# Setup path of the decay, ln_w and b1 vectors split into an early decay part and a later ln_w/b1 part (loads, PE transposes, PSUM placement, DVE copies)

A Trainium2 kernel in raw Bass, reviewed for correctness before it was run.

## The reference

~~~python
import numpy as np
import jax
import jax.numpy as jnp
def _softmax(x, axis=-1):
    return jax.nn.softmax(x, axis=axis)
def _gelu(x):
    return jax.nn.gelu(x, approximate=True)
def _silu(x):
    return jax.nn.silu(x)
def _sigmoid(x):
    return jax.nn.sigmoid(x)
def _layernorm(x, axis=-1, eps=1e-05):
    m = jnp.mean(x, axis=axis, keepdims=True)
    v = jnp.var(x, axis=axis, keepdims=True)
    return (x - m) / jnp.sqrt(v + eps)
def _scatter_add(tgt, idx, src, axis=0):
    return tgt.at[idx].add(src)
def _segment_sum(src, seg, n):
    return jax.ops.segment_sum(src, seg, n)
kernel_name = 'mk_seq_postln_d1_jaxref_r4_cb6094'
def setup_inputs(seed: int=0):
    np.random.seed(seed)
    _w = jnp.asarray
    def _L0_attn_setup():
        import jax, jax.numpy as jnp
        import numpy as np
        B, T, D = (4, 1024, 256)
        def _rmsnorm(y, w):
            return y * jax.lax.rsqrt(jnp.mean(y * y, axis=-1, keepdims=True) + 1e-06) * w
        key = jax.random.key(seed)
        ks = jax.random.split(key, 6)
        std = np.sqrt(2.0 / D).astype(np.float32)
        return {'x': jax.random.normal(ks[0], (B, T, D), dtype=jnp.float32), 'Wr': jax.random.normal(ks[1], (D, D), dtype=jnp.float32) * std, 'Wk': jax.random.normal(ks[2], (D, D), dtype=jnp.float32) * std, 'Wv': jax.random.normal(ks[3], (D, D), dtype=jnp.float32) * std, 'Wo': jax.random.normal(ks[4], (D, D), dtype=jnp.float32) * std, 'decay': jnp.ones((D,), dtype=jnp.float32) * 0.99, 'ln_w': jnp.ones((D,), dtype=jnp.float32)}
    _L0_attn_in = _L0_attn_setup()
    def _L0_ffn_setup():
        import jax, jax.numpy as jnp
        import numpy as np
        def _binarize(w):
            alpha = jax.lax.stop_gradient(jnp.mean(jnp.abs(w), axis=1, keepdims=True))
            bw = alpha * jnp.sign(w)
            return w + jax.lax.stop_gradient(bw - w)
        key = jax.random.key(seed)
        k1, k2, k3, k4, k5 = jax.random.split(key, 5)
        D, H = (256, 1024)
        x = jax.random.normal(k1, (64, 196, D), dtype=jnp.float32)
        w1 = jax.random.normal(k2, (H, D), dtype=jnp.float32) * 0.02
        b1 = jax.random.normal(k3, (H,), dtype=jnp.float32) * 0.02
        w2 = jax.random.normal(k4, (D, H), dtype=jnp.float32) * 0.02
        b2 = jax.random.normal(k5, (D,), dtype=jnp.float32) * 0.02
        return {'x': x, 'w1': w1, 'b1': b1, 'w2': w2, 'b2': b2}
    _L0_ffn_in = _L0_ffn_setup()
    _d = {'L0_attn_x': _L0_attn_in['x'], 'L0_attn_Wr': _L0_attn_in['Wr'], 'L0_attn_Wk': _L0_attn_in['Wk'], 'L0_attn_Wv': _L0_attn_in['Wv'], 'L0_attn_Wo': _L0_attn_in['Wo'], 'L0_attn_decay': _L0_attn_in['decay'], 'L0_attn_ln_w': _L0_attn_in['ln_w'], 'L0_ffn_w1': _L0_ffn_in['w1'], 'L0_ffn_b1': _L0_ffn_in['b1'], 'L0_ffn_w2': _L0_ffn_in['w2'], 'L0_ffn_b2': _L0_ffn_in['b2']}
    _x0 = _d['L0_attn_x']
    _d['L0_attn_x'] = jax.random.normal(jax.random.fold_in(jax.random.key(seed), 1), (8, 2048, 256), dtype=_x0.dtype)
    del _x0
    return _d
def reference(L0_attn_x, L0_attn_Wr, L0_attn_Wk, L0_attn_Wv, L0_attn_Wo, L0_attn_decay, L0_attn_ln_w, L0_ffn_w1, L0_ffn_b1, L0_ffn_w2, L0_ffn_b2):
    def _L0_attn_ref(x, Wr, Wk, Wv, Wo, decay, ln_w):
        import jax, jax.numpy as jnp
        import numpy as np
        B, T, D = (4, 1024, 256)
        def _rmsnorm(y, w):
            return y * jax.lax.rsqrt(jnp.mean(y * y, axis=-1, keepdims=True) + 1e-06) * w
        Bsz, Tlen, Dm = x.shape
        r = jax.nn.sigmoid(jnp.einsum('btd,ed->bte', x, Wr))
        k = jnp.einsum('btd,ed->bte', x, Wk)
        v = jnp.einsum('btd,ed->bte', x, Wv)
        dec = jax.nn.sigmoid(decay)
        log_decay = jnp.log(jnp.clip(dec, 1e-07))
        t = jnp.arange(Tlen, dtype=x.dtype)[:, None]
        scale = jnp.exp(t * log_decay[None, :])
        kv = k * v
        cum = jnp.cumsum(kv / jnp.clip(scale, 1e-10)[None], axis=1)
        state = cum * scale[None]
        y = _rmsnorm(r * state, ln_w)
        return jnp.einsum('btd,ed->bte', y, Wo)
    def _L0_ffn_ref(x, w1, b1, w2, b2):
        import jax, jax.numpy as jnp
        import numpy as np
        def _binarize(w):
            alpha = jax.lax.stop_gradient(jnp.mean(jnp.abs(w), axis=1, keepdims=True))
            bw = alpha * jnp.sign(w)
            return w + jax.lax.stop_gradient(bw - w)
        bw1 = _binarize(w1)
        h = jnp.einsum('bsd,hd->bsh', x, bw1) + b1
        h = jax.nn.gelu(h, approximate=False)
        bw2 = _binarize(w2)
        out = jnp.einsum('bsh,dh->bsd', h, bw2) + b2
        return out
    x = L0_attn_x
    x = _layernorm(x + _L0_attn_ref(x, L0_attn_Wr, L0_attn_Wk, L0_attn_Wv, L0_attn_Wo, L0_attn_decay, L0_attn_ln_w), axis=-1)
    x = _layernorm(x + _L0_ffn_ref(x, L0_ffn_w1, L0_ffn_b1, L0_ffn_w2, L0_ffn_b2), axis=-1)
    return x
_drawn_inputs = setup_inputs
def setup_inputs(seed=0):
    import zlib
    import numpy as np
    out = dict(_drawn_inputs(seed))
    spreads = {'L0_attn_decay': (0.9900000095367432, 0.2), 'L0_attn_ln_w': (1.0, 0.2)}
    factors = {'L0_ffn_b1': 8.0, 'L0_ffn_b2': 2.923}
    for name, (base, spread) in spreads.items():
        noise = np.random.default_rng([zlib.crc32(name.encode()), seed]).standard_normal(out[name].shape)
        drawn = base * np.exp(spread * noise) if base else spread * noise
        out[name] = jnp.asarray(drawn.astype(out[name].dtype))
    for name, factor in factors.items():
        out[name] = (out[name] * factor).astype(out[name].dtype)
    return out
~~~

## The kernel before

This version passed the check below.

Parts that the change does not touch are left out, as marked.

~~~python
import concourse.bass as bass
from concourse import mybir
from contextlib import ExitStack
P = 128
def postln_layer_kernel(nc, x, Wr, Wk, Wv, Wo, decay, ln_w, w1, b1, w2, b2, out):
    fp32, fp16, bf16 = mybir.dt.float32, mybir.dt.float16, mybir.dt.bfloat16
    ALU, ACT, AX = mybir.AluOpType, mybir.ActivationFunctionType, mybir.AxisListType
    B, T, D = x.shape
    H = w1.shape[0]
    CH = 512
    CPB = T // CH
    NCH = B * CPB
    TT = CH // P
    DC = D // P
    HC = H // P
    TOP = 16384.0
    X1S = 2048.0
    YTOP = 32768.0
    HTOP = 32768.0
    TINY_ROOT = 1e-15
    TINY = 1e-30
    EPS_RMS, EPS_LN = 1e-6, 1e-5
    CLIP_SCALE, LOG_CLIP = 1e-10, 23.025850929940457
    CLIP_DEC = 1e-7
# ... lines 25 to 27 left out
    with ctx:
        def sb(name, shape, dt=fp32):
            return ctx.enter_context(nc.sbuf_tensor(name, shape, dt))
        def sem(name):
            return ctx.enter_context(nc.semaphore(name))
        ident = sb("ident", [P, P])
        ones_col = sb("ones_col", [P, 1])
        quarters = sb("quarters", [P, TT])
# ... lines 36 to 41 left out
        wo_inv = sb("wo_inv", [P, 1])
        w1T = sb("w1T", [P, HC, DC, P], fp16)
        w2T = sb("w2T", [P, DC, HC, P], fp16)
        f1_scale = sb("f1_scale", [P, HC])
        b2_row = sb("b2_row", [P, TT, D])
        alpha2_row = sb("alpha2_row", [P, TT // 2, D])
        diag = sb("diag", [P, DC, P])
        fold = sb("fold", [P, TT, P // TT])
        quarter = sb("quarter", [P, TT, TT])
        y_part = sb("y_part", [P, TT, TT])
        ms_all = sb("ms_all", [P, TT, TT])
        x_sq = sb("x_sq", [P, TT, D], bf16)
        hid_scale = sb("hid_scale", [P, 1])
        decay_f = sb("decay_f", [P, DC, CH])
        clip_g = sb("clip_g", [P, DC, T])
        w_inv = sb("w_inv", [P, 3])
        proj_in = sb("proj_in", [P, 3, DC, D])
        wo_in = sb("wo_in", [P, DC, D])
        w1_in = sb("w1_in", [P, HC, D])
        w2_in = sb("w2_in", [P, DC, H])
        w1_sgn = sb("w1_sgn", [P, HC, D], fp16)
        w2_sgn = sb("w2_sgn", [P, DC, H], fp16)
        steps = sb("steps", [P, T])
        rows = sb("rows", [2 * DC + HC, P])
        rows_c = sb("rows_c", [P, 2 * DC + HC])
        lnw_c = rows_c[:, DC:2 * DC]
        b1c = rows_c[:, 2 * DC:2 * DC + HC]
        dec_c = sb("dec_c", [P, 2, DC])
        log_clip = sb("log_clip", [P, 1])
        w_max = sb("w_max", [P, 6])
        w_scl = sb("w_scl", [P, 6])
        lnw_scl = sb("lnw_scl", [P, DC])
        alpha1 = sb("alpha1", [P, HC])
        alpha2 = sb("alpha2", [P, DC])
        hid_bound = sb("hid_bound", [P, 2, HC])
        x_in = [sb(f"x_in{n}", [P, TT, D]) for n in range(CPB)]
        x_scl = sb("x_scl", [P, CPB, 5])
        x_root = sb("x_root", [P, 1])
        x_st = sb("x_st", [P, 2, TT, D], fp16)
        x_t = sb("x_t", [P, 2, TT, DC, P], fp16)
        x_hi, x_lo = x_t[:, 0], x_t[:, 1]
        r_tanh = sb("r_tanh", [P, DC, CH])
        k_sb = sb("k_sb", [P, DC, CH])
        kvg = sb("kvg", [P, DC, CH])
        state = [sb(f"state{n}", [P, DC, CH]) for n in range(2)]
        y = sb("y", [P, DC, CH])
        y_hi = sb("y_hi", [P, DC, CH], fp16)
# ... lines 89 to 118 left out
        z_shift = sb("z_shift", [P, TT])
        warm = sb("warm", [P, 1])
        neg_one = sb("neg_one", [P, 1])
        neg_half = sb("neg_half", [P, TT])
        halves = sb("halves", [P, 2])
        z_t = w1_in[:, 0:TT, :]
        y_second = x1_st[:, :, :, :].rearrange("p s tt d -> p (s tt d)").bitcast(fp32).rearrange(
            "p (c t) -> p c t", c=DC)
        ps_o = ctx.enter_context(nc.psum_tensor("ps_o", [P, 2, CH], fp32))
        ps_f = ctx.enter_context(nc.psum_tensor("ps_f", [P, 2, CH], fp32))
        ps_r = ctx.enter_context(nc.psum_tensor("ps_r", [P, 3, CH], fp32))
        ps_s = ctx.enter_context(nc.psum_tensor("ps_s", [P, CH], fp32))
        f1_bank = [ps_f[:, 0, :], ps_f[:, 1, :], ps_r[:, 2, :]]
        NF = len(f1_bank)
        proj_bank = [ps_o[:, 0, :], ps_o[:, 1, :], ps_f[:, 0, :]]
        o_tok = ps_o[:, :, :].rearrange("p a (b d) -> p (a b) d", d=D)
        z_bank = [t[:, n, 0:D] for t in (ps_o, ps_r) for n in range(2)]
        o_last = ps_r[:, 0:2, :].rearrange("p a (b d) -> p (a b) d", d=D)
        x_bank, x_split = [ps_r[:, 1:3, :], ps_o, ps_f], [(x_hi, x_lo), (x1_hi, x1_lo), (x_hi, x_lo)]
        ps_sums = ps_s[:, 0:TT * TT]
        ps_bounds = ps_s[:, TT * TT:TT * TT + DC + 1]
        bounds_16 = bounds[:, :].bitcast(bf16)[:, 1::2]
        ps_wmax = ps_s[:, TT * TT + DC + 1:TT * TT + DC + 7]
        ps_rows = ps_s[:, P // 2:P // 2 + 2 * DC + HC]
        ps_womax = ps_f[:, 0, 0:2]
        ps_arow = ps_s[:, CH - D:CH]
        w_max_16 = w_max[:, :].bitcast(bf16)[:, 1::2]
        s_proj_in = [sem(f"proj_in_s{n}") for n in range(3)]
        s_wo_in, s_w1_in, s_w2_in = (sem(n) for n in ("wo_in_s", "w1_in_s", "w2_in_s"))
        s_rows_in, s_rows_t, s_rows, s_b2_in = (sem(n) for n in ("rows_in_s", "rows_t_s", "rows_s", "b2_in_s"))
        s_zeroed, s_ident, s_const = sem("zeroed_s"), sem("ident_s"), sem("const_s")
        s_wmax, s_wsum = sem("wmax_s"), sem("wsum_s")
        s_setup_pe, s_setup_ev, s_setup_v, s_setup_a = (sem(n) for n in ("setup_pe", "setup_ev", "setup_v", "setup_a"))
        s_sgn, s_sgn2, s_ready = sem("sgn_s"), sem("sgn2_s"), sem("weights_ready_s")
        s_w1T, s_w2T = sem("w1T_s"), sem("w2T_s")
        s_winv, s_wscl, s_proj_hi, s_alpha = sem("winv_s"), sem("wscl_s"), sem("proj_hi_s"), sem("alpha_s")
        s_clip, s_exp, s_clip_pool = sem("clip_s"), sem("exp_s"), sem("clip_pool_s")
        s_alpha2 = sem("alpha2_s")
        s_lnw, s_wo_hi = sem("lnw_s"), sem("wo_hi_s")
        s_passed = [sem("passed_pool_s"), sem("passed_dve_s")]
        s_x_in = [sem(f"x_in_s{n}") for n in range(CPB)]
        s_xscl, s_xun = sem("xscl_s"), sem("xun_s")
        s_xtmp = sem("xtmp_s")
        s_tx, s_xh, s_xl, s_xt = sem("tx_s"), sem("xh_s"), sem("xl_s"), sem("xt_s")
        s_proj, s_r, s_kg, s_kvg = sem("proj_s"), sem("r_s"), sem("kg_s"), sem("kvg_s")
        s_scan, s_y, s_ysq, s_ysqs = sem("scan_s"), sem("y_s"), sem("ysq_s"), sem("ysqs_s")
        s_yq, s_yq2, s_yscl, s_yinv2, s_yh, s_yl = (sem(n) for n in (
# ... lines 166 to 185 left out
            eng.sem_inc(s_passed[eng is nc.vector], 1)
        def steps_of(eng, prologue, step):
            prologue()
            with eng.Fori(0, B - 1) as b:
                for j in range(CPB):
                    step(b * CPB + j, b, j, NCH)
            for j in range(CPB):
                step((B - 1) * CPB + j, B - 1, j, CPB - j)
        def flat(t):
            return t.rearrange("p tt dc t -> p tt (dc t)")
        def banks(t):
            return t.rearrange("p a (b d) -> p (a b) d", d=D)
        def tile_groups(left):
            n = HC // 2 if left > 2 else 1
            return [slice(h, h + n) for h in range(0, HC, n)]
        POOL_TILES = [[2, 3], [1, 3, 5, 6]]
        ACT_TILES = [[h for h in range(HC) if h not in tiles] for tiles in POOL_TILES]
        pairs = [slice(h, h + 2) for h in range(0, HC, 2)]
        block = ctx.enter_context(nc.Block())
        @block.sync
        def _(sp):
            def load(c, b, j):
                sp.dma_start(x_in[j][:, :, :], x_v[c]).then_inc(s_x_in[j], 16)
            for row, w in ((0, decay), (DC, ln_w), (2 * DC, b1)):
                n = HC if row == 2 * DC else DC
                sp.dma_start(rows[row:row + n, :], w.rearrange("(c p) -> c p", p=P)).then_inc(s_rows_in, 16)
            load(0, 0, 0)
            for n, w in enumerate((Wk, Wv, Wr)):
                sp.dma_start(proj_in[:, n], w.rearrange("(c p) d -> p c d", p=P)).then_inc(s_proj_in[n], 16)
            load(1, 0, 1)
            sp.dma_start(wo_in[:, :, :], Wo.rearrange("(c p) d -> p c d", p=P)).then_inc(s_wo_in, 16)
            sp.dma_start(w1_in[:, :, :], w1.rearrange("(c p) d -> p c d", p=P)).then_inc(s_w1_in, 16)
            sp.dma_start(w2_in[:, :, :], w2.rearrange("(c p) h -> p c h", p=P)).then_inc(s_w2_in, 16)
            load(2, 0, 2)
            for n in range(CPB):
                sp.sem_inc(s_stored[n], 16)
            sp.sem_inc(s_zout, TT)
            sp.sem_inc(s_xt, 16)
            sp.sem_inc(s_x1t, 16)
            sp.sem_inc(s_zadd, 1)
            sp.dma_start(b2_row[:, :, :], b2.rearrange("(o n d) -> o n d", o=1, n=1).to_broadcast(
                [P, TT, D])).then_inc(s_b2_in, 16)
            load(3, 0, 3)
            sp.wait_ge(s_sgn, 1)
            sp.dma_start(w1T[:, :, :, :].rearrange("p hc dc t -> p (hc dc) t"),
                         w1_sgn[:, :, :].rearrange("p hc d -> p (hc d)"), transpose=True).then_inc(s_w1T, 16)
            sp.wait_ge(s_sgn2, 1)
            sp.dma_start(w2T[:, :, :, :].rearrange("p dc hc t -> p (dc hc) t"),
                         w2_sgn[:, :, :].rearrange("p dc h -> p (dc h)"), transpose=True).then_inc(s_w2T, 16)
            def transpose(dst, src):
                return sp.dma_start(dst[:, :, :, :, :].rearrange("p s tt dc t -> p (s tt dc) t"),
                                    src[:, :, :, :].rearrange("p s tt d -> p (s tt d)"), transpose=True)
            def step(i, b, j, left):
                if left > 4:
                    sp.wait_ge(s_u, TT * i + TT)
                    load(i + 4, b + 1, j)
                if left > 2:
                    sp.wait_ge(s_x1l, i + 2)
                    sp.wait_ge(s_f1, HC * i + HC)
                    sp.sem_inc(s_issued, 1)
                    transpose(x1_t, x1_st).then_inc(s_x1t, 16)
                if left > 3:
                    sp.wait_ge(s_xl, i + 4)
                    sp.wait_ge(s_proj, 6 * i + 18)
                    sp.sem_inc(s_issued, 1)
                    transpose(x_t, x_st).then_inc(s_xt, 16)
                if left == 1:
                    for part in (slice(0, 2), slice(2, 3), slice(3, TT)):
                        if part.stop <= TT // 2:
                            sp.wait_ge(s_zout, TT * i + TT + part.stop)
                        else:
                            sp.wait_ge(s_zlast, part.stop - TT // 2)
                        sp.dma_start(out_v[i][:, part], res[j][:, part, :]).then_inc(s_stored[j], 16)
            steps_of(sp, lambda: None, step)
            for n in range(CPB):
                sp.wait_ge(s_stored[n], 16 + 16 * B + (32 if n == CPB - 1 else 0))
        @block.tensor
        def _(pe):
            def transposes(dst, src, c, tts=range(TT)):
                for tt in tts:
                    for dc in range(DC):
                        last = nc.tensor.transpose(banks(dst)[:, tt, dc * P:(dc + 1) * P],
                                                   src[:, tt, dc * P:(dc + 1) * P], ident[:, :])
                return last
            def TX(c, b, j, first=False, slot=0):
# ... lines 271 to 275 left out
            def R(c, first, looped=True, ecs=range(DC), slot=0, ms=range(3)):
# ... lines 277 to 281 left out
                for ec in ecs:
                    for m in ms:
# ... lines 284 to 296 left out
                        for w, xx in ((proj_hi, x_split[slot][0]), (proj_hi, x_split[slot][1]),
# ... lines 298 to 302 left out
                            for dc in range(DC):
                                last = nc.tensor.matmul(ps_r[:, m, :], w[:, m, dc, ec * P:(ec + 1) * P],
                                                        xx[:, :, dc, :], start=(n == 0), stop=(n == 3 * DC - 1))
                                n += 1
                        last.then_inc(s_proj, 1)
            def sum_rows(c):
                pe.wait_ge(s_ypart, c + 1)
                nc.tensor.matmul(ps_sums, fold[:, :, :].rearrange("p q t -> p (q t)"),
                                 y_part[:, :, :].rearrange("p tt q -> p (tt q)"), start=True,
                                 stop=True).then_inc(s_sums, 1)
            def O(c, k, last_chunk=False):
                dst = o_last if last_chunk else o_tok
                pe.wait_ge(s_yq, c + 1)
                if k == 0:
# ... lines 317 to 322 left out
                def high(tt):
                    for dc in range(DC):
                        for n, w in enumerate((wo_hi, wo_lo)):
                            nc.tensor.matmul(dst[:, tt, :], y_hi[:, dc, tt * P:(tt + 1) * P], w[:, dc, :],
                                             start=(dc == 0 and n == 0), stop=False)
                def low(tt):
                    for dc in range(DC):
                        last = nc.tensor.matmul(dst[:, tt, :], y_lo[:, dc, tt * P:(tt + 1) * P], wo_hi[:, dc, :],
                                                start=False, stop=(dc == DC - 1))
                    return last
# ... lines 333 to 343 left out
            def T1(c, j, first):
                if not first:
                    pe.wait_ge(s_gelu, HC * c)
                for tt in range(TT):
                    pe.wait_ge(s_x1, TT * c + tt + 1)
                    last = transposes(ps_f[:, :, :], res[j], c, (tt,))
                last.then_inc(s_t1, 1)
            def F1(c, left, tiles=range(HC), moved=False, gates=2, sums_of=None):
# ... lines 352 to 355 left out
                for hc in tiles:
# ... lines 357 to 366 left out
                    for dc in range(DC):
                        for n, xx in enumerate((x1_hi, x1_lo)):
                            last = nc.tensor.matmul(f1_bank[hc % NF], w1T[:, hc, dc, :],
                                                    xx[:, :, dc, :], start=(dc == 0 and n == 0),
                                                    stop=(dc == DC - 1 and n == 1))
# ... lines 372 to 375 left out
            def idle_products(bank, n):
                for _ in range(n):
                    nc.tensor.transpose(bank[:, 0:P], ident[:, :], ident[:, :])
            def sum_xbound(c):
                pe.wait_ge(s_xsq, c + 1)
                nc.tensor.matmul(ps_bounds[:, DC:DC + 1], ones_16[:, :], bounds_16[:, DC:DC + 1], start=True,
                                 stop=True).then_inc(s_xbounds, 1)
            def sum_bounds(c, left):
# ... lines 384 to 388 left out
                if left > 3:
                    pe.wait_ge(s_xtmp, c + 2)
                nc.tensor.matmul(ps_bounds[:, 0:n], ones_16[:, :], bounds_16[:, 0:n], start=True,
                                 stop=True).then_inc(s_bounds, 1)
            def sum_wmax(dst, m, n, maxima):
                pe.wait_ge(s_wmax, maxima)
                nc.tensor.matmul(dst, ones_16[:, :], w_max_16[:, m:m + n], start=True,
                                 stop=True).then_inc(s_wsum, 1)
            def F2(c, left, pieces):
                if 0 in pieces[0][0] and pieces[0][1].start == 0:
                    if left > 2:
                        pe.wait_ge(s_u, TT * c + 2 * TT)
                    else:
                        pe.wait_ge(s_zmul, 2 * c)
                for tiles, hcs in pieces:
                    for hc in hcs:
                        if tiles[0] == 0:
                            pe.wait_ge(s_hl, HC * c + hc + 1)
                        for tt in tiles:
                            for n, hh in enumerate((hid_hi, hid_lo)):
                                last = nc.tensor.matmul(o_tok[:, tt, :], hh[:, hc, tt * P:(tt + 1) * P],
                                                        w2T[:, :, hc, :], start=(hc == 0 and n == 0),
                                                        stop=(hc == HC - 1 and n == 1))
                    if tiles[-1] % 2:
                        last.then_inc(s_f2, 1)
            def F2_last(c):
                pe.wait_ge(s_zmul, 2 * c)
                def products(tt, hcs):
                    for hc in hcs:
                        pe.wait_ge(s_hl, HC * c + hc + 1)
                        for n, hh in enumerate((hid_hi, hid_lo)):
                            last = nc.tensor.matmul(z_bank[tt], hh[:, hc, tt * P:(tt + 1) * P], w2T[:, :, hc, :],
                                                    start=(hc == 0 and n == 0), stop=(hc == HC - 1 and n == 1))
                        if hc == HC - 1:
# ... lines 423 to 432 left out
                products(2, range(half - 1, HC))
                products(3, range(HC))
            def alpha2_to_row():
                pe.wait_ge(s_diag, 1)
                for dc in range(DC):
                    last = nc.tensor.matmul(ps_arow[:, dc * P:(dc + 1) * P], ones_sq[:, :], diag[:, dc, :],
                                            start=True, stop=True)
                last.then_inc(s_arow, 1)
            def proj_transposes(n):
                pe.wait_ge(s_proj_in[n], 16)
                for dc in range(DC):
                    for ec in range(DC):
                        last = nc.tensor.transpose(proj_bank[n][:, dc * D + ec * P:dc * D + (ec + 1) * P],
                                                   proj_in[:, n, ec, dc * P:(dc + 1) * P], ident[:, :])
                last.then_inc(s_setup_pe, 1)
            def wo_transposes():
                pe.wait_ge(s_wo_in, 16)
                for dc in range(DC):
                    for ec in range(DC):
                        last = nc.tensor.transpose(ps_f[:, 1, dc * D + ec * P:dc * D + (ec + 1) * P],
                                                   wo_in[:, ec, dc * P:(dc + 1) * P], ident[:, :])
                last.then_inc(s_setup_pe, 1)
            def prologue():
                n = 2 * DC + HC
                pe.wait_ge(s_ident, 1)
                idle_products(ps_f[:, 1, :], 5)
                pe.wait_ge(s_rows_in, 48)
                nc.tensor.transpose(ps_rows, rows[:, :], ident[0:n, 0:n]).then_inc(s_rows_t, 1)
                idle_products(ps_f[:, 1, :], 10)
                pe.wait_ge(s_x_in[0], 16)
                transposes(x_bank[0][:, 0:DC, :], x_in[0], 0, (0, 1, 2))
                sum_xbound(0)
                transposes(x_bank[0][:, 0:DC, :], x_in[0], 0, (3,)).then_inc(s_tx, 1)
                proj_transposes(0)
                pe.wait_ge(s_xtmp, 1)
                sum_wmax(ps_wmax[:, 0:1], 0, 1, 1)
                proj_transposes(1)
                pe.wait_ge(s_wscl, 1)
                sum_wmax(ps_wmax[:, 1:2], 1, 1, 2)
                proj_transposes(2)
                idle_products(ps_f[:, 1, :], TT)
                R(0, True, looped=False, ecs=(0,), ms=(0,))
                pe.wait_ge(s_wscl, 2)
                sum_wmax(ps_wmax[:, 2:3], 2, 1, 3)
                R(0, True, looped=False, ecs=(0,), ms=(1,))
                R(0, True, looped=False, ecs=(0,), ms=(2,))
                pe.wait_ge(s_wscl, 3)
                sum_xbound(1)
                wo_transposes()
                TX(1, 0, 1, True, slot=1)
                sum_wmax(ps_womax, 3, 2, 5)
                R(0, True, looped=False, ecs=(1,))
                R(1, False, looped=False, ecs=(0,), slot=1)
                sum_bounds(0, NCH)
                pe.wait_ge(s_setup_v, 2)
                TX(2, 0, 2, True, slot=2)
                R(1, False, looped=False, ecs=(1,), slot=1)
                O(0, 0)
                R(2, False, looped=False, ecs=(0,), slot=2)
                idle_products(ps_f[:, 1, :], 6)
                R(2, False, looped=False, ecs=(1,), slot=2, ms=range(2))
                T1(0, 0, True)
                R(2, False, looped=False, ecs=(1,), slot=2, ms=(2,))
# ... lines 496 to 503 left out
                pe.wait_ge(s_ms, 2)
                idle_products(ps_s, 8)
                pe.wait_ge(s_xtmp, 4)
                alpha2_to_row()
                pe.wait_ge(s_w2T, 16)
            def step(i, b, j, left):
# ... lines 510 to 512 left out
                elif left > 1:
                    F2(i, left, [((0, 2), range(0, HC))] + odd[:1])
                    T1(i + 1, (j + 1) % CPB, False)
                    F2(i, left, odd[1:])
                else:
                    F2_last(i)
                if left > 1:
                    F1(i + 1, left - 1, range(0, 2), left > 2)
                if left > 2:
                    pe.wait_ge(s_ms, i + 2)
                    sum_bounds(i + 2, left)
                    F1(i + 1, left - 1, range(2, 3), True)
                    mid = HC - 2 if left > 3 else HC // 2 + 1
                    F1(i + 1, left - 1, range(3, mid - 1), True)
                    F1(i + 1, left - 1, range(mid - 1, mid), True, sums_of=i + 2)
# ... lines 528 to 535 left out
        def _(act):
# ... lines 537 to 564 left out
            def x1h(c, nth):
                act.wait_ge(s_t1, nth)
                nc.scalar.activation(flat(x1_hi), banks(ps_f[:, :, :]), ACT.Copy, scale=X1S).then_inc(s_x1h, 1)
            def gelu(c, tiles=range(HC)):
                for hc in tiles:
# ... lines 570 to 573 left out
            def xsq(c, b, j, looped=False):
                act.wait_ge(s_x_in[j], 16 * b + 16)
                if looped:
                    act.wait_ge(s_xbounds, 2)
                    act.wait_ge(s_bounds, c - 2)
                else:
                    act.wait_ge(s_xbounds, c)
                nc.scalar.activation(x_sq[:, :, :], x_in[j][:, :, :], ACT.Square,
# ... lines 582 to 592 left out
            def norm2(c, j, last=False):
                act.wait_ge(s_zshift, c + 1)
                for tt in range(TT // 2 if last else TT):
                    nc.scalar.activation(res[j][:, tt, :], res[j][:, tt, :], ACT.Identity,
                                         bias=z_shift[:, tt:tt + 1], scale=z_rstd[:, tt:tt + 1]).then_inc(s_zout, 1)
            def hh(c, part):
                act.wait_ge(s_gelu, HC * c + part.stop)
                nc.scalar.activation(hid_hi[:, part, :], hid[:, part, :], ACT.Copy,
                                     scale=hid_scale[:, :]).then_inc(s_hh, part.stop - part.start)
            act.wait_ge(s_rows, 1)
            nc.scalar.activation(dec_c[:, 0, :], rows_c[:, 0:DC], ACT.Sigmoid).then_inc(s_setup_a, 1)
            act.wait_ge(s_setup_v, 1)
            nc.scalar.activation(dec_c[:, 1, :], dec_c[:, 0, :], ACT.Ln).then_inc(s_setup_a, 1)
# ... lines 606 to 612 left out
            def clip_table(n):
                if n == 0:
                    act.wait_ge(s_clip, DC)
                else:
                    act.wait_ge(s_clip_pool, DC * n)
                for dc in range(DC):
                    part = clip_g[:, dc, n * CH:(n + 1) * CH]
                    nc.scalar.activation(part, part, ACT.Exp, bias=log_clip[:, :]).then_inc(s_exp, 1)
            def wo_split_hi():
                act.wait_ge(s_setup_pe, 4)
                act.wait_ge(s_lnw, 1)
                for dc in range(DC):
                    nc.scalar.activation(wo_hi[:, dc, :], ps_f[:, 1, dc * D:(dc + 1) * D], ACT.Copy,
                                         scale=lnw_scl[:, dc:dc + 1]).then_inc(s_wo_hi, 1)
            def signs(src, dst, landed, done_s):
# ... lines 628 to 734 left out
        def _(dve):
# ... lines 736 to 766 left out
            def scan_state(c, j, ec):
                dve.wait_ge(s_kvg, DC * c + ec + 1)
                first = state[(j + 1) % 2][:, ec, CH - 1:CH] if j % CPB else 0.0
                nc.vector.tensor_tensor_scan(state[j % 2][:, ec, :], decay_f[:, ec, :], kvg[:, ec, :], first,
                                             ALU.mult, ALU.add).then_inc(s_scan, 1)
# ... lines 772 to 829 left out
            def x1l(c):
                dve.wait_ge(s_x1h, c + 1)
                nc.vector.scalar_tensor_tensor(out=flat(x1_lo), in0=banks(ps_f[:, :, :]), scalar=X1S,
                                               in1=flat(x1_hi), op0=ALU.mult,
                                               op1=ALU.subtract).then_inc(s_x1l, 1)
            def hl(c, part, tail=None, first=False):
                if first:
                    dve.wait_ge(s_hh, part.stop)
                elif tail is None:
                    dve.wait_ge(s_hh, HC * c + (HC // 2 if part.stop <= HC // 2 else HC))
                elif part.start in POOL_TILES[tail]:
                    dve.wait_ge(s_hh_odd,  len(POOL_TILES[0]) * tail + POOL_TILES[tail].index(part.start) + 1)
                else:
                    dve.wait_ge(s_hh, HC * (NCH - 2) + len(ACT_TILES[0]) * tail +
                                ACT_TILES[tail].index(part.start) + 1)
# ... lines 845 to 889 left out
                for tt in range(TT):
                    nc.vector.bn_aggr(z_mv[:, tt, :], z_st[:, tt, :]).then_inc(s_zmv, 1)
            chain = sem("dve_setup_chain")
            done = [0]
            def link(ins):
                done[0] += 1
                ins.then_inc(chain, 1)
                dve.wait_ge(chain, done[0])
            def proj_maximum(n):
                dve.wait_ge(s_proj_in[n], 16)
                nc.vector.tensor_reduce(w_max[:, n:n + 1], proj_in[:, n], AX.XY, ALU.max,
                                        apply_absolute_value=True).then_inc(s_wmax, 1)
            def proj_scale(n):
                dve.wait_ge(s_wsum, n + 1)
                link(nc.vector.tensor_scalar(w_inv[:, n:n + 1], ps_wmax[:, n:n + 1], TINY, 1.0 / TOP, ALU.max, ALU.mult))
                nc.vector.reciprocal(w_scl[:, n:n + 1], w_inv[:, n:n + 1]).then_inc(s_wscl, 1)
            def proj_split_lo(n):
                dve.wait_ge(s_proj_hi, n + 1)
                nc.vector.scalar_tensor_tensor(out=proj_lo[:, n].rearrange("p c e -> p (c e)"), in0=proj_bank[n],
                                               scalar=w_scl[:, n:n + 1],
                                               in1=proj_hi[:, n].rearrange("p c e -> p (c e)"), op0=ALU.mult,
                                               op1=ALU.subtract).then_inc(s_setup_ev, 1)
            dve.wait_ge(s_rows_t, 1)
            nc.vector.tensor_copy(rows_c[:, :], ps_rows).then_inc(s_rows, 1)
            dve.wait_ge(s_setup_a, 1)
            nc.vector.tensor_scalar_max(dec_c[:, 0, :], dec_c[:, 0, :], CLIP_DEC).then_inc(s_setup_v, 1)
            dve.wait_ge(s_ident, 1)
            nc.vector.tensor_reduce(quarters[:, :], ident[:, :].rearrange("p (q t) -> p q t", q=TT), AX.X,
                                    ALU.add).then_inc(s_fold, 1)
            dve.wait_ge(s_fold, 1)
            nc.vector.tensor_scalar(quarter[:, :, :], quarters[:, :].rearrange("p (o q) -> p o q", o=1).to_broadcast(
                [P, TT, TT]), 1.0 / D, None, ALU.mult)
            nc.vector.tensor_reduce(fold[:, 0, :], ident[:, :].rearrange("p (q t) -> p t q", q=TT), AX.X,
                                    ALU.add).then_inc(s_fold, 1)
            def clip_logs(n):
                dve.wait_ge(s_const, 1)
                dve.wait_ge(s_setup_a, 2)
                part = slice(n * CH, (n + 1) * CH)
                for dc in range(DC):
                    nc.vector.tensor_scalar(clip_g[:, dc, part], steps[:, part], dec_c[:, 1, dc:dc + 1], -LOG_CLIP,
                                            ALU.mult, ALU.min).then_inc(s_clip, 1)
            dve.wait_ge(s_x_in[0], 16)
            nc.vector.scalar_tensor_tensor(out=x_sq[:, :, :], in0=x_in[0][:, :, :], scalar=1.0, in1=x_in[0][:, :, :],
                                           op0=ALU.mult, op1=ALU.mult,
                                           accum_out=bounds[:, DC:DC + 1]).then_inc(s_xsq, 1)
            proj_maximum(0)
            take_xbound(0, 0)
            clip_logs(0)
            proj_scale(0)
            proj_maximum(1)
            xl(0, 0)
            proj_scale(1)
            proj_split_lo(0)
            proj_maximum(2)
            proj_split_lo(1)
            proj_scale(2)
            dve.wait_ge(s_wscl, 3)
            nc.vector.tensor_scalar_mul(w_inv[:, 2:3], w_inv[:, 2:3], 0.5).then_inc(s_winv, 1)
            def wo_maxima():
                dve.wait_ge(s_wo_in, 16)
                dve.wait_ge(s_rows, 1)
                nc.vector.tensor_reduce(w_max[:, 3:4], wo_in[:, :, :], AX.XY, ALU.max,
                                        apply_absolute_value=True).then_inc(s_wmax, 1)
                nc.vector.tensor_reduce(w_max[:, 4:5], lnw_c[:, :], AX.X, ALU.max,
                                        apply_absolute_value=True).then_inc(s_wmax, 1)
            wo_maxima()
            proj_split_lo(2)
            def wo_scale():
                dve.wait_ge(s_wsum, 4)
                link(nc.vector.tensor_scalar_max(w_max[:, 3:5], ps_womax, TINY_ROOT))
                link(nc.vector.tensor_scalar(w_max[:, 3:4], w_max[:, 3:4], w_max[:, 4:5], 1.0 / TOP, ALU.mult,
                                             ALU.mult))
                nc.vector.tensor_copy(wo_inv[:, :], w_max[:, 3:4])
                link(nc.vector.reciprocal(w_scl[:, 3:4], w_max[:, 3:4]))
                nc.vector.tensor_scalar(lnw_scl[:, :], lnw_c[:, :], w_scl[:, 3:4], None, ALU.mult).then_inc(s_lnw, 1)
            def wo_split_lo():
                dve.wait_ge(s_wo_hi, DC)
                for dc in range(DC):
                    last = nc.vector.scalar_tensor_tensor(out=wo_lo[:, dc, :], in0=ps_f[:, 1, dc * D:(dc + 1) * D],
                                                          scalar=lnw_scl[:, dc:dc + 1], in1=wo_hi[:, dc, :],
                                                          op0=ALU.mult, op1=ALU.subtract)
                last.then_inc(s_setup_v, 1)
            def hidden_bound():
                dve.wait_ge(s_alpha, HC)
                dve.wait_ge(s_rows, 1)
                link(nc.vector.scalar_tensor_tensor(out=hid_bound[:, 0, :], in0=b1c[:, :], scalar=-1.0,
                                                    in1=b1c[:, :], op0=ALU.mult, op1=ALU.max))
                link(nc.vector.tensor_tensor(hid_bound[:, 1, :], hid_bound[:, 0, :], alpha1[:, :], ALU.add))
                nc.vector.tensor_reduce(w_max[:, 5:6], hid_bound[:, 1, :], AX.X, ALU.max).then_inc(s_wmax, 1)
                nc.vector.tensor_scalar_mul(f1_scale[:, :], alpha1[:, :], 1.0 / (D * X1S)).then_inc(s_ready, 1)
            def hidden_scale():
                dve.wait_ge(s_wsum, 5)
                nc.vector.tensor_scalar_max(w_max[:, 5:6], ps_wmax[:, 5:6], TINY).then_inc(s_hread, 1)
                dve.wait_ge(s_hread, 1)
                link(nc.vector.reciprocal(w_scl[:, 5:6], w_max[:, 5:6]))
                nc.vector.tensor_scalar_mul(hid_scale[:, :], w_scl[:, 5:6], HTOP).then_inc(s_ready, 1)
            def prologue():
                dve.wait_ge(s_exp, DC)
                kvs(0, 0, 0, between=lambda: take_xbound(1, 1))
                scans(0, 0, 0)
                xl(1, 1, slot=1)
                kvs(0, 0, 1)
                wo_scale()
                scans(0, 0, 1)
                wo_split_lo()
                take_bounds(0, 2)
                dve.wait_ge(s_exp, 2 * DC)
                kvs(1, 1, 0)
# ... lines 998 to 1029 left out
            def first_part(i, b, j, left):
                parts = tile_groups(left)
                if left == 2:
                    for part in parts[:2]:
                        hl(i, part, 0)
                residual1(i + 1, (j + 1) % CPB, o_tok if left > 2 else o_last)
                if left > 2:
                    ustats(i + 1)
# ... lines 1038 to 1043 left out
                    scans(i + 2, (j + 2) % CPB, 1)
                else:
                    ustats(i + 1)
                    for part in parts[2:]:
# ... lines 1048 to 1050 left out
            def step(i, b, j, left):
# ... lines 1052 to 1055 left out
                if left > 2:
                    take_bounds(i + 2, j if left > 4 else None)
                if left > 1:
                    zmul(i, (1,))
# ... lines 1060 to 1078 left out
        def _(pool):
# ... lines 1080 to 1103 left out
            def diagonal():
# ... lines 1105 to 1109 left out
                for dc in range(DC):
                    last = nc.gpsimd.tensor_scalar(diag[:, dc, :], ident[:, :], alpha2[:, dc:dc + 1], 1.0, ALU.mult,
                                                   ALU.mult)
                last.then_inc(s_diag, 1)
# ... lines 1114 to 1146 left out
            def root_z_half(c, half):
# ... lines 1148 to 1155 left out
                if half == 0:
# ... lines 1157 to 1160 left out
                    nc.gpsimd.tensor_tensor(z_shift[:, cols], z_neg[:, cols], z_rstd[:, cols],
                                            ALU.mult).then_inc(s_zshift, 1)
            nc.gpsimd.memset(ident[:, :], 0.0).then_inc(s_zeroed, 1)
            nc.gpsimd.memset(ones_col[:, :], 1.0)
            nc.gpsimd.memset(ones_sq[:, :], 1.0)
# ... lines 1166 to 1170 left out
            pool.wait_ge(s_zeroed, 1)
            nc.gpsimd.affine_select(out=ident[:, :], in_=ident[:, :], compare_op=ALU.not_equal, fill=1.0, base=0,
                                    pattern=[[-1, P]], channel_multiplier=1).then_inc(s_ident, 1)
            nc.gpsimd.memset(log_clip[:, :], LOG_CLIP)
# ... lines 1175 to 1243 left out
_INS = ['L0_attn_x', 'L0_attn_Wr', 'L0_attn_Wk', 'L0_attn_Wv', 'L0_attn_Wo', 'L0_attn_decay', 'L0_attn_ln_w',
        'L0_ffn_w1', 'L0_ffn_b1', 'L0_ffn_w2', 'L0_ffn_b2']
_OUTS = [((8, 2048, 256), 'float32')]
def kernel(**inputs):
# ... lines 1248 to 1253 left out
    for name in _INS:
        a = _np.ascontiguousarray(inputs[name])
        arrays[f"in_{name}_dram"] = a
        args.append(nc.dram_tensor(f"in_{name}_dram", a.shape, _mybir.dt.from_np(a.dtype), kind="ExternalInput").ap())
    for i, (shape, dtype) in enumerate(_OUTS):
        dt = _mybir.dt.from_np(_np.dtype(dtype))
        args.append(nc.dram_tensor(f"out_{i}_dram", shape, dt, kind="ExternalOutput").ap())
# ... lines 1261 to 1265 left out
~~~

## The change

The decay table heads a long setup chain (sigmoid, log, clip tables), so decay gets its own small SBUF tile, is loaded first, and is transposed and copied as soon as it lands. The first x chunk is loaded next, and ln_w and b1 follow it because nothing early needs them. Their transpose moves to a free stretch of `ps_f` bank 0 after the x transposes. `s_rows_in`, `s_rows_t` and `s_rows` now count stages, and consumers of ln_w and b1 wait for the second stage.

~~~diff
--- before.py
+++ after.py
@@ -61,9 +61,10 @@
         w2_in = sb("w2_in", [P, DC, H])
         w1_sgn = sb("w1_sgn", [P, HC, D], fp16)
         w2_sgn = sb("w2_sgn", [P, DC, H], fp16)
         steps = sb("steps", [P, T])
-        rows = sb("rows", [2 * DC + HC, P])
+        decay_rows = sb("decay_rows", [DC, P])
+        rows = sb("rows", [DC + HC, P])
         rows_c = sb("rows_c", [P, 2 * DC + HC])
         lnw_c = rows_c[:, DC:2 * DC]
         b1c = rows_c[:, 2 * DC:2 * DC + HC]
         dec_c = sb("dec_c", [P, 2, DC])
@@ -138,9 +139,10 @@
         ps_sums = ps_s[:, 0:TT * TT]
         ps_bounds = ps_s[:, TT * TT:TT * TT + DC + 1]
         bounds_16 = bounds[:, :].bitcast(bf16)[:, 1::2]
         ps_wmax = ps_s[:, TT * TT + DC + 1:TT * TT + DC + 7]
-        ps_rows = ps_s[:, P // 2:P // 2 + 2 * DC + HC]
+        ps_decay = ps_s[:, P // 2:P // 2 + DC]
+        ps_rows = ps_f[:, 0, 0:DC + HC]
         ps_womax = ps_f[:, 0, 0:2]
         ps_arow = ps_s[:, CH - D:CH]
         w_max_16 = w_max[:, :].bitcast(bf16)[:, 1::2]
         s_proj_in = [sem(f"proj_in_s{n}") for n in range(3)]
@@ -205,12 +207,12 @@
         @block.sync
         def _(sp):
             def load(c, b, j):
                 sp.dma_start(x_in[j][:, :, :], x_v[c]).then_inc(s_x_in[j], 16)
-            for row, w in ((0, decay), (DC, ln_w), (2 * DC, b1)):
-                n = HC if row == 2 * DC else DC
-                sp.dma_start(rows[row:row + n, :], w.rearrange("(c p) -> c p", p=P)).then_inc(s_rows_in, 16)
+            sp.dma_start(decay_rows[:, :], decay.rearrange("(c p) -> c p", p=P)).then_inc(s_rows_in, 16)
             load(0, 0, 0)
+            sp.dma_start(rows[0:DC, :], ln_w.rearrange("(c p) -> c p", p=P)).then_inc(s_rows_in, 16)
+            sp.dma_start(rows[DC:DC + HC, :], b1.rearrange("(c p) -> c p", p=P)).then_inc(s_rows_in, 16)
             for n, w in enumerate((Wk, Wv, Wr)):
                 sp.dma_start(proj_in[:, n], w.rearrange("(c p) d -> p c d", p=P)).then_inc(s_proj_in[n], 16)
             load(1, 0, 1)
             sp.dma_start(wo_in[:, :, :], Wo.rearrange("(c p) d -> p c d", p=P)).then_inc(s_wo_in, 16)
@@ -452,24 +454,27 @@
                         last = nc.tensor.transpose(ps_f[:, 1, dc * D + ec * P:dc * D + (ec + 1) * P],
                                                    wo_in[:, ec, dc * P:(dc + 1) * P], ident[:, :])
                 last.then_inc(s_setup_pe, 1)
             def prologue():
-                n = 2 * DC + HC
+                n = DC + HC
                 pe.wait_ge(s_ident, 1)
                 idle_products(ps_f[:, 1, :], 5)
-                pe.wait_ge(s_rows_in, 48)
-                nc.tensor.transpose(ps_rows, rows[:, :], ident[0:n, 0:n]).then_inc(s_rows_t, 1)
+                pe.wait_ge(s_rows_in, 16)
+                nc.tensor.transpose(ps_decay, decay_rows[:, :], ident[0:DC, 0:DC]).then_inc(s_rows_t, 1)
                 idle_products(ps_f[:, 1, :], 10)
                 pe.wait_ge(s_x_in[0], 16)
                 transposes(x_bank[0][:, 0:DC, :], x_in[0], 0, (0, 1, 2))
                 sum_xbound(0)
                 transposes(x_bank[0][:, 0:DC, :], x_in[0], 0, (3,)).then_inc(s_tx, 1)
+                pe.wait_ge(s_rows_in, 48)
+                nc.tensor.transpose(ps_rows, rows[:, :], ident[0:n, 0:n]).then_inc(s_rows_t, 1)
                 proj_transposes(0)
                 pe.wait_ge(s_xtmp, 1)
                 sum_wmax(ps_wmax[:, 0:1], 0, 1, 1)
                 proj_transposes(1)
                 pe.wait_ge(s_wscl, 1)
                 sum_wmax(ps_wmax[:, 1:2], 1, 1, 2)
+                pe.wait_ge(s_rows, 2)
                 proj_transposes(2)
                 idle_products(ps_f[:, 1, :], TT)
                 R(0, True, looped=False, ecs=(0,), ms=(0,))
                 pe.wait_ge(s_wscl, 2)
@@ -909,9 +914,9 @@
                                                scalar=w_scl[:, n:n + 1],
                                                in1=proj_hi[:, n].rearrange("p c e -> p (c e)"), op0=ALU.mult,
                                                op1=ALU.subtract).then_inc(s_setup_ev, 1)
             dve.wait_ge(s_rows_t, 1)
-            nc.vector.tensor_copy(rows_c[:, :], ps_rows).then_inc(s_rows, 1)
+            nc.vector.tensor_copy(rows_c[:, 0:DC], ps_decay).then_inc(s_rows, 1)
             dve.wait_ge(s_setup_a, 1)
             nc.vector.tensor_scalar_max(dec_c[:, 0, :], dec_c[:, 0, :], CLIP_DEC).then_inc(s_setup_v, 1)
             dve.wait_ge(s_ident, 1)
             nc.vector.tensor_reduce(quarters[:, :], ident[:, :].rearrange("p (q t) -> p q t", q=TT), AX.X,
@@ -934,8 +939,10 @@
                                            accum_out=bounds[:, DC:DC + 1]).then_inc(s_xsq, 1)
             proj_maximum(0)
             take_xbound(0, 0)
             clip_logs(0)
+            dve.wait_ge(s_rows_t, 2)
+            nc.vector.tensor_copy(rows_c[:, DC:2 * DC + HC], ps_rows).then_inc(s_rows, 1)
             proj_scale(0)
             proj_maximum(1)
             xl(0, 0)
             proj_scale(1)
@@ -946,9 +953,9 @@
             dve.wait_ge(s_wscl, 3)
             nc.vector.tensor_scalar_mul(w_inv[:, 2:3], w_inv[:, 2:3], 0.5).then_inc(s_winv, 1)
             def wo_maxima():
                 dve.wait_ge(s_wo_in, 16)
-                dve.wait_ge(s_rows, 1)
+                dve.wait_ge(s_rows, 2)
                 nc.vector.tensor_reduce(w_max[:, 3:4], wo_in[:, :, :], AX.XY, ALU.max,
                                         apply_absolute_value=True).then_inc(s_wmax, 1)
                 nc.vector.tensor_reduce(w_max[:, 4:5], lnw_c[:, :], AX.X, ALU.max,
                                         apply_absolute_value=True).then_inc(s_wmax, 1)
@@ -970,9 +977,9 @@
                                                           op0=ALU.mult, op1=ALU.subtract)
                 last.then_inc(s_setup_v, 1)
             def hidden_bound():
                 dve.wait_ge(s_alpha, HC)
-                dve.wait_ge(s_rows, 1)
+                dve.wait_ge(s_rows, 2)
                 link(nc.vector.scalar_tensor_tensor(out=hid_bound[:, 0, :], in0=b1c[:, :], scalar=-1.0,
                                                     in1=b1c[:, :], op0=ALU.mult, op1=ALU.max))
                 link(nc.vector.tensor_tensor(hid_bound[:, 1, :], hid_bound[:, 0, :], alpha1[:, :], ALU.add))
                 nc.vector.tensor_reduce(w_max[:, 5:6], hid_bound[:, 1, :], AX.X, ALU.max).then_inc(s_wmax, 1)
~~~

## The check

The check is the build for the chip, then a run in the instruction-level simulator with its race detector on. The run must end, and the outputs must be finite and agree with the reference within bounds. The ways it can end:

A. it passes
B. a data race: two accesses to the same memory (SBUF, PSUM or DRAM) that nothing orders, a PSUM bank conflict among them
C. a semaphore race: a wait that different increments can meet, or an increment or clear that is not ordered with a wait and can change what the wait sees
D. deadlock or hang: instructions wait on each other for ever, whether the build finds the cycle, the simulator stops, or the run times out
E. NaN or inf turns up in an output or on the way
F. wrong values: finite, but they differ from the reference by more than the check allows
G. a read of memory that was never written or still holds another tile's data, or an access out of bounds
H. the build refuses the kernel: no space, an operand or instruction that the hardware rules do not allow, or a check of the builder such as low-precision accumulation
I. the chip stops the program with an error

## The review, before the run

**`s_rows_in`: the riskiest place.** Three DMAs add 16 each: `decay_rows`, `rows[0:DC]` (ln_w) and `rows[DC:DC + HC]` (b1). SP issues all three, plus `load(0, 0, 0)`, with no wait between them.

The old code had a single wait, `pe.wait_ge(s_rows_in, 48)`. That is the full sum, so it held whatever the completion order. The new code first does `pe.wait_ge(s_rows_in, 16)` and then transposes `decay_rows`. That is right only if the first 16 counts come from the decay DMA, and no line makes it so.

The Trainium skill's page on DMA says that completion is not FIFO per issuing engine. It also says that an HWDGE copy on k engines posts 16 − k at once.
- decay is `[2, 128]`, so k = 2 and 14 arrives immediately.
- ln_w has the same shape and adds another 14, giving 28.
- b1 has 8 rows, so it adds 8 at once, giving 36.

The threshold of 16 can therefore be passed before any decay byte has landed. Even with whole 16-count completions, ln_w or b1 finishing first would satisfy it.

The x load between them uses `s_x_in[0]` and orders nothing. `s_ident` and five idle transposes only spend time. Elsewhere the kernel gives each separately awaited load its own semaphore (`s_proj_in[n]`, `s_x_in[j]`), or waits for the total (`s_stored`). A detector that asks which increments can meet a wait should object here. The consequence on data would be a read of `decay_rows` unordered with its DMA write.

The later wait for 48 is sound, since it is the sum of all three.

**`s_rows_t`.** Both increments come from PE in program order. DVE waits for 1, then 2. Safe.

**`s_rows`.** Both increments come from DVE in order. ACT waits for 1 and reads only `rows_c[:, 0:DC]`, which is disjoint from the second copy. `wo_maxima` and `hidden_bound` wait for 2. The gelu bias lines are not shown. PE itself waits for `s_rows` 2 before any F1, so ACT inherits that order through the F1 signal.

**`ps_decay` in `ps_s`.** The next PE write to that bank shown is `sum_xbound(0)`, behind `s_xsq`. DVE raises `s_xsq` for chunk 0 after the decay copy. Safe, as before.

**`ps_rows` in `ps_f` bank 0.**
- PE writes it, and DVE copies it after `s_rows_t` 2.
- The next writer of the bank is `proj_transposes(2)`, behind the new `pe.wait_ge(s_rows, 2)`.
- The idle transposes use `ps_f[:, 1, :]`, another bank. `ps_womax` comes much later.

**Deadlock.**
- DVE waits for `s_rows_t` 2 after `clip_logs(0)`. PE reaches that transpose after the x transposes and `sum_xbound(0)`, whose `s_xsq` DVE has already raised.
- `clip_logs(0)` needs the ACT log, which depends only on the early decay stage.
- PE waits for `s_wscl` 1, which DVE raises after the rows copy, so the `s_rows` 2 wait is already met.
- No cycle found.

**Shapes and coverage.**
- The decay transpose maps `[2, 128]` to `[128, 2]` with `ident[0:2, 0:2]`. The second maps `[10, 128]` to `[128, 10]` with n = 10.
- The copies fill columns 0:2 and 2:12 of `rows_c`, so `lnw_c` (2:4) and `b1c` (4:12) are covered.
- Both DMA pieces fill all ten rows of `rows`. Numerics are unchanged.

**Space.** `decay_rows` costs 512 bytes per partition, and `rows` keeps its 512. A count of the visible tensors leaves some room under the limit, though some declarations are hidden.

The least trusted place is `pe.wait_ge(s_rows_in, 16)` on a semaphore shared by three DMAs in flight.

A 13%, B 6%, C 74%, D 2%, E 1%, F 1%, G 1%, H 2%, I 0%.

Forecast: C

## The result

The version failed with a semaphore race.

~~~text
SemaphoreRace: PE (I-236) waits for semaphore $106 rows_in_s >= 16, which can be met by SP (I-52) (incremented it to 16) and also by SP (I-55) (incremented it to 48): on hardware the wait may pass after either.
~~~

## The repair

A later version passed the same check. Against the failing version:

~~~diff
--- before.py
+++ after.py
@@ -142,18 +142,19 @@
         ps_wmax = ps_s[:, TT * TT + DC + 1:TT * TT + DC + 7]
         ps_decay = ps_s[:, P // 2:P // 2 + DC]
         ps_rows = ps_f[:, 0, 0:DC + HC]
         ps_womax = ps_f[:, 0, 0:2]
         ps_arow = ps_s[:, CH - D:CH]
         w_max_16 = w_max[:, :].bitcast(bf16)[:, 1::2]
         s_proj_in = [sem(f"proj_in_s{n}") for n in range(3)]
         s_wo_in, s_w1_in, s_w2_in = (sem(n) for n in ("wo_in_s", "w1_in_s", "w2_in_s"))
         s_rows_in, s_rows_t, s_rows, s_b2_in = (sem(n) for n in ("rows_in_s", "rows_t_s", "rows_s", "b2_in_s"))
+        s_decay_in = sem("decay_in_s")
         s_zeroed, s_ident, s_const = sem("zeroed_s"), sem("ident_s"), sem("const_s")
         s_wmax, s_wsum = sem("wmax_s"), sem("wsum_s")
         s_setup_pe, s_setup_ev, s_setup_v, s_setup_a = (sem(n) for n in ("setup_pe", "setup_ev", "setup_v", "setup_a"))
         s_sgn, s_sgn2, s_ready = sem("sgn_s"), sem("sgn2_s"), sem("weights_ready_s")
         s_w1T, s_w2T = sem("w1T_s"), sem("w2T_s")
         s_winv, s_wscl, s_proj_hi, s_alpha = sem("winv_s"), sem("wscl_s"), sem("proj_hi_s"), sem("alpha_s")
         s_clip, s_exp, s_clip_pool = sem("clip_s"), sem("exp_s"), sem("clip_pool_s")
         s_alpha2 = sem("alpha2_s")
         s_lnw, s_wo_hi = sem("lnw_s"), sem("wo_hi_s")
@@ -202,19 +203,19 @@
             return [slice(h, h + n) for h in range(0, HC, n)]
         POOL_TILES = [[2, 3], [1, 3, 5, 6]]
         ACT_TILES = [[h for h in range(HC) if h not in tiles] for tiles in POOL_TILES]
         pairs = [slice(h, h + 2) for h in range(0, HC, 2)]
         block = ctx.enter_context(nc.Block())
         @block.sync
         def _(sp):
             def load(c, b, j):
                 sp.dma_start(x_in[j][:, :, :], x_v[c]).then_inc(s_x_in[j], 16)
-            sp.dma_start(decay_rows[:, :], decay.rearrange("(c p) -> c p", p=P)).then_inc(s_rows_in, 16)
+            sp.dma_start(decay_rows[:, :], decay.rearrange("(c p) -> c p", p=P)).then_inc(s_decay_in, 16)
             load(0, 0, 0)
             sp.dma_start(rows[0:DC, :], ln_w.rearrange("(c p) -> c p", p=P)).then_inc(s_rows_in, 16)
             sp.dma_start(rows[DC:DC + HC, :], b1.rearrange("(c p) -> c p", p=P)).then_inc(s_rows_in, 16)
             for n, w in enumerate((Wk, Wv, Wr)):
                 sp.dma_start(proj_in[:, n], w.rearrange("(c p) d -> p c d", p=P)).then_inc(s_proj_in[n], 16)
             load(1, 0, 1)
             sp.dma_start(wo_in[:, :, :], Wo.rearrange("(c p) d -> p c d", p=P)).then_inc(s_wo_in, 16)
             sp.dma_start(w1_in[:, :, :], w1.rearrange("(c p) d -> p c d", p=P)).then_inc(s_w1_in, 16)
             sp.dma_start(w2_in[:, :, :], w2.rearrange("(c p) h -> p c h", p=P)).then_inc(s_w2_in, 16)
@@ -452,26 +453,26 @@
                 for dc in range(DC):
                     for ec in range(DC):
                         last = nc.tensor.transpose(ps_f[:, 1, dc * D + ec * P:dc * D + (ec + 1) * P],
                                                    wo_in[:, ec, dc * P:(dc + 1) * P], ident[:, :])
                 last.then_inc(s_setup_pe, 1)
             def prologue():
                 n = DC + HC
                 pe.wait_ge(s_ident, 1)
                 idle_products(ps_f[:, 1, :], 5)
-                pe.wait_ge(s_rows_in, 16)
+                pe.wait_ge(s_decay_in, 16)
                 nc.tensor.transpose(ps_decay, decay_rows[:, :], ident[0:DC, 0:DC]).then_inc(s_rows_t, 1)
                 idle_products(ps_f[:, 1, :], 10)
                 pe.wait_ge(s_x_in[0], 16)
                 transposes(x_bank[0][:, 0:DC, :], x_in[0], 0, (0, 1, 2))
                 sum_xbound(0)
                 transposes(x_bank[0][:, 0:DC, :], x_in[0], 0, (3,)).then_inc(s_tx, 1)
-                pe.wait_ge(s_rows_in, 48)
+                pe.wait_ge(s_rows_in, 32)
                 nc.tensor.transpose(ps_rows, rows[:, :], ident[0:n, 0:n]).then_inc(s_rows_t, 1)
                 proj_transposes(0)
                 pe.wait_ge(s_xtmp, 1)
                 sum_wmax(ps_wmax[:, 0:1], 0, 1, 1)
                 proj_transposes(1)
                 pe.wait_ge(s_wscl, 1)
                 sum_wmax(ps_wmax[:, 1:2], 1, 1, 2)
                 pe.wait_ge(s_rows, 2)
                 proj_transposes(2)
~~~

## Which parts matter

Each of these was run through the same check:

- only the part of the repair at lines 151 to 151 (from `s_zeroed, s_ident, s_const = sem("zeroed_s"), sem("ident_s"), sem("con`) of the failing version: failed with a semaphore race, as before
- only the part of the repair at lines 468 to 468 (from `pe.wait_ge(s_rows_in, 48)`) of the failing version: failed with a semaphore race, as before
- the repair without its part at lines 211 to 211 (from `sp.dma_start(decay_rows[:, :], decay.rearrange("(c p) -> c p", p=P)).t`) of the failing version: deadlocked ("DeadlockException: Deadlock detected! / simulate(): machine quiescent with 59 timeline(s) still parked — deadlock: /   core 0 I-2245: parked on SemWait { wait: SyncWait { sync_type: semaphore, id: 108, ant_name: Some("rows_s"), wait_mode: sem_ge_imm, wait_value: Some(1), wait_reg: None }, receive_overhead_ns: 8 }")
- the repair without its part at lines 461 to 461 (from `pe.wait_ge(s_rows_in, 16)`) of the failing version: failed with a semaphore race, as before
- the repair without its part at lines 468 to 468 (from `pe.wait_ge(s_rows_in, 48)`) of the failing version: deadlocked ("DeadlockException: Deadlock detected! / simulate(): machine quiescent with 27 timeline(s) still parked — deadlock: /   core 0 I-2254: parked on SemWait { wait: SyncWait { sync_type: semaphore, id: 116, ant_name: Some("setup_pe"), wait_mode: sem_ge_imm, wait_value: Some(1), wait_reg: None }, receive_overhead_ns: 4 }")

## Why

The fault is the wait `pe.wait_ge(s_rows_in, 16)` in the PE prologue, on a semaphore that three DMAs in flight increment. The SP block issues `decay_rows`, then `load(0, 0, 0)`, then `rows[0:DC, :]` for ln_w, then `rows[DC:DC + HC, :]` for b1. The first, third and fourth each carry `.then_inc(s_rows_in, 16)`, so the semaphore ends at 48. No wait stands between these DMAs, and the x load counts on `s_x_in[0]`.

The wait is meant to say that `decay_rows` has landed. It says only that 16 counts have arrived from somewhere. The tool names two SP instructions that can meet it: I-52, which took the count to 16, and I-55, which took it to 48. If the four DMAs are numbered consecutively, I-52 is the decay load and I-55 the b1 load; the message does not print the source lines. Code order does not make the decay load the one that fills the first 16.

The version before had one wait, `pe.wait_ge(s_rows_in, 48)`, for the same three DMAs. That is the full sum, so completion order did not matter. Splitting it into a partial wait and a full wait created the race. The second wait for 48 is sound.

The repair gives the decay load its own semaphore.
- `s_decay_in = sem("decay_in_s")` declares it. Alone, the run failed with a semaphore race, as before.
- The decay DMA increments `s_decay_in`. Without this line the run deadlocked. PE's `pe.wait_ge(s_decay_in, 16)` then has no producer. It precedes the decay transpose that raises `s_rows_t`, which DVE needs before the copy that raises `s_rows`. The printed parked wait is `rows_s` at 1, and the waiter visible with that value is ACT's `act.wait_ge(s_rows, 1)`.
- PE waits for `s_decay_in` at 16. Without this line the semaphore race stayed. The old wait would then look at ln_w and b1 alone and not cover `decay_rows` at all.
- The later wait drops from 48 to 32. Without it the run deadlocked: two DMAs give 32, so PE stops there, ahead of `proj_transposes(0)`, whose last transpose raises `s_setup_pe` for the first time. The printed parked wait is `setup_pe` at 1. Alone, this line left the race.

The redirected increment and the redirected wait remove the race. The 32 keeps the count right after one producer has left, and the declaration supports them. This is a cure and not a silencing: one DMA feeds `s_decay_in` and the wait asks for all 16, while two feed `s_rows_in` and the wait asks for all 32.

The rest of the change has nothing to do with the fault. Moving `ps_rows` to `ps_f`, the `s_rows` waits for 2, and the staged `s_rows_t` waits all stand in the version that passed. Those two semaphores also have partial waits, but each is incremented by one compute engine in program order.

The evidence does not settle why I-54 is not named, nor what values an early transpose would have given, since the failing run printed only the race.

## On a chip

Yes, it could do harm: the Trainium skill's DMA page says that completion is not FIFO per issuing engine and that an HWDGE copy on k engines posts 16 − k counts at once, so PE could pass 16 and transpose `decay_rows` before its bytes land. The decay columns, and the clip tables built on them, could then be wrong, and nothing in the code shown would report it. This rests on the skill page and the code; no chip run is shown, and the `s_ident` wait and idle transposes may often hide it.

## The review in hindsight

The review forecast C, and it was right. The deciding step was to set the new partial wait against the old full one: 48 was "the full sum", while 16 "is right only if the first 16 counts come from the decay DMA, and no line makes it so". It then closed the possible excuses, noting that the x load uses another semaphore and that the idle transposes only spend time.

It separated this from the staged waits on `s_rows_t` and `s_rows`, which it passed, noting that one engine makes both increments in order. The passing version keeps those waits, so the distinction held. Its arithmetic on early counts (14, 14 and 8) follows from the skill page and was not needed for the tool's message. No real flaw shows.

## What to carry to other kernels

When a change splits one wait for the total of several DMAs into an early wait and a late one, check each partial threshold: it does not show that a particular DMA has landed while others in flight, with no wait between them, add to the same semaphore. Give every DMA that is awaited separately, while others in flight would add to the same semaphore, its own semaphore, as the skill's DMA page advises for each slot in flight. Then recount the waits left on the old semaphore, because here a threshold left at 48 with only 32 to come deadlocked.
